# A change to a kernel

A Trainium2 kernel in raw Bass. Each change is traced through the code before it is run; then its result is given, and at the end why.

## The inputs

From the reference program:

~~~python
kernel_name = 'mk_adaln_ffn_d1_seqx_r8_fed4b7'
~~~

The reference program's inputs, by name, type and shape:

~~~text
x: float32 [32, 32, 512]
itok_B_2_6: int32 [32]
L0_cond_W_gate: float32 [1376, 512]
L0_cond_W_up: float32 [1376, 512]
L0_cond_W_down: float32 [512, 1376]
L0_cond_A_gate: float32 [1, 16, 16, 512]
L0_cond_B_gate: float32 [1, 16, 1376, 16]
L0_cond_A_up: float32 [1, 16, 16, 512]
L0_cond_B_up: float32 [1, 16, 1376, 16]
L0_cond_A_down: float32 [1, 16, 16, 1376]
L0_cond_B_down: float32 [1, 16, 512, 16]
L0_ffn_router_weight: float32 [64, 512]
L0_ffn_router_bias: float32 [64]
L0_ffn_expert_bias: float32 [64, 512]
~~~

## The kernel

This version passes the check below. Parts that the changes do not touch are left out, as marked.

~~~python
from contextlib import ExitStack
import concourse.bass as bass
from concourse import mybir
F32 = mybir.dt.float32
F32R = mybir.dt.float32r
I32 = mybir.dt.int32
ALU = mybir.AluOpType
ACT = mybir.ActivationFunctionType
AX_X = mybir.AxisListType.X
P = 128
SEQ = 32
RANK = 16
ADAPTERS = 16
H = 512
F = 1376
E = 64
BATCH = 32
TOKENS = BATCH * SEQ
HC = H // P
FC = -(-F // P)
ROWS = P // RANK
GT = ROWS * SEQ
BT = 512
BLOCKS = TOKENS // BT
assert BLOCKS == 2
GB = BT // GT
BB = BT // SEQ
GROUPS = BLOCKS * GB
TC = BT // P
MATS = 2
GU = MATS * P
A_GU = MATS * HC * RANK
# ... lines 33 to 38 left out
RS = 6
A_POOL = 7
LOWEST = -3.4028235e38
class Step:
    def __init__(self, blk, first, pair=None):
        run = 0 if pair is None else 2 * pair
        self.blk = blk
        self.known = first if pair is None else None
        self.j = first + run
        self.n = blk * FC + first + run
        self.slot = (blk * FC + first) % 2
        self.fills = (blk * FC + first) // 2 + 1 + (0 if pair is None else pair)
        self.first, self.pair = first, pair
    def shift(self, by):
        if self.known is not None and self.known + by >= FC:
            return Step(self.blk + 1, self.known + by - FC)
        return Step(self.blk, self.first + by, self.pair)
    def early(self):
        return self.known is not None and self.n < EARLY
    def reuses(self):
        return self.known is None or self.n >= 2
def steps(eng, blk, body, tail=None):
    head, tail = HEAD[blk], TAIL[blk] if tail is None else tail
    for j in range(head):
        body(Step(blk, j))
    with eng.Fori(0, (FC - head - tail) // 2, 1) as pair:
        body(Step(blk, head, pair))
        body(Step(blk, head + 1, pair))
    for j in range(FC - tail, FC):
        body(Step(blk, j))
T_ORDER = [(0, 0), (0, 1)]
for _b in range(BLOCKS):
# ... lines 71 to 76 stand in the diff
    with ctx:
        def sb(name, shape, dt=F32):
            return ctx.enter_context(nc.sbuf_tensor(name, shape, dt))
        def bank(name):
            return ctx.enter_context(nc.psum_tensor(name, [P, 512], F32))
        def sem(name):
            return ctx.enter_context(nc.semaphore(name))
        x_raw = sb("x_raw", [P, HC, BT])
        w_raw = [sb(f"w_raw{s}", [P, HC * GU + H]) for s in range(2)]
        b_raw = [sb(f"b_raw{s}", [P, GB, GU]) for s in range(2)]
        bd_raw = sb("bd_raw", [P, GB, H])
        a_raw = sb("a_raw", [P, BATCH, A_ROW])
        x_s = [[sb(f"x_{k}{b}", [P, HC, BT], F32R) for k in ("hi", "lo")] for b in range(BLOCKS)]
        w_s = [[sb(f"w_{k}{s}", [P, HC * GU + H], F32R) for k in ("hi", "lo")] for s in range(2)]
        b_s = [[sb(f"b_{k}{s}", [P, GB, GU], F32R) for k in ("hi", "lo")] for s in range(2)]
        ad_s = [[sb(f"ad_{k}{s}", [P, BB * RANK], F32R) for k in ("hi", "lo")] for s in range(2)]
        bd_s = [sb(f"bd_{k}", [P, GB, H], F32R) for k in ("hi", "lo")]
        agu_s = [sb(f"agu_{k}", [P, MATS * HC, BB * RANK], F32R) for k in ("hi", "lo")]
        t_s = [[sb(f"t{m}_{k}", [P, BT], F32R) for k in ("hi", "lo")] for m in range(3)]
        act_s = [[sb(f"act_{k}{s}", [P, BT], F32R) for k in ("hi", "lo")] for s in range(2)]
        t_f = sb("t_f", [P, BT])
        silu = sb("silu", [P, BT])
        act_f = sb("act_f", [P, BT])
        down = sb("down", [P, HC, BT])
        logits = sb("logits", [P, TC, E])
        probs = sb("probs", [P, TC, E])
        rest = sb("rest", [P, TC, E])
        row_sum = sb("row_sum", [P, TC])
        row_inv = sb("row_inv", [P, TC])
        top8 = sb("top8", [P, TC, 8])
        w_t = sb("w_t", [2 * E, BT], F32R)
        wsum = sb("wsum", [P, BT])
        ebias = down[:, 0, :]
        mask = sb("mask", [P, GT + P])
        block_diag = mask[:, 0:GT]
        ident = mask[:, GT:GT + P]
        ident_r = sb("ident_r", [P, P], F32R)
        ones = sb("ones", [2 * E, P], F32R)
        wr = sb("wr", [P, HC, E])
        rbias = sb("rbias", [1, E])
        ebias_hi = sb("ebias_hi", [2 * E, H], F32R)
        ebias_lo = sb("ebias_lo", [E, H], F32R)
# ... lines 119 to 124 left out
        gate_ps = bank("gate_ps")
        up_ps = bank("up_ps")
        down_ps = [bank(f"down_ps{h}") for h in range(HC)]
        td_ps = bank("td_ps")
        aux_ps = bank("aux_ps")
# ... lines 130 to 140 left out
        x_loaded = [sem(f"x_loaded{b}") for b in range(BLOCKS)]
# ... lines 142 to 145 left out
        a_loaded = [sem(f"a_loaded{b}") for b in range(BLOCKS)]
# ... lines 147 to 162 left out
        d_lo = sem("d_lo")
        bd_hi = sem("bd_hi")
        bd_lo = sem("bd_lo")
        t_masked = sem("t_masked")
        t_hi = sem("t_hi")
        t_lo = sem("t_lo")
# ... lines 169 to 171 left out
        down_done = sem("down_done")
        td_done = sem("td_done")
# ... lines 174 to 176 left out
        act_lo = sem("act_lo")
        block_done = sem("block_done")
        down_v = sem("down_v")
        down_a = sem("down_a")
        logits_done = sem("logits_done")
        router_step = sem("router_step")
        exp_done = sem("exp_done")
        weights_done = sem("weights_done")
        wt_done = sem("wt_done")
        wt_hi = sem("wt_hi")
        wt_lo = sem("wt_lo")
        wsum_done = sem("wsum_done")
        wsum_copied = sem("wsum_copied")
        scaled_v = sem("scaled_v")
        scaled_p = sem("scaled_p")
        added_v = sem("added_v")
        added_p = sem("added_p")
        mix_done = sem("mix_done")
        mixed = sem("mixed")
        stored = sem("stored")
        def raw(tile):
            return tile.bitcast(F32)
        block = ctx.enter_context(nc.Block())
        @block.sync
        def _(sp):
            sp.dma_start(adapter_sb[:, :], adapter).then_inc(adapter_loaded, 16)
            sp.dma_start(x_raw[:, 0:1, :], x_t[:, 0:1, 0:BT]).then_inc(x_first, 16)
            def w_row(j):
                return w_in[bass.ds(j, 1), :, :].rearrange("a p n -> (a p) n")
            def load_w(st):
                if st.reuses():
                    sp.wait_ge(d_lo, st.n - 1)
                sp.dma_start(w_raw[st.slot][:, :], w_row(st.j)).then_inc(w_loaded[st.slot], 16)
# ... lines 210 to 215 left out
            sp.dma_start(w_raw[0][:, 0:HC * GU], w_in[0, :, 0:HC * GU]).then_inc(gu_early[0], 16)
            sp.dma_start(rows_sb[:, :], adapter_rows).then_inc(rows_loaded, 16)
            sp.dma_start(lane_sb[:, :], lane).then_inc(rows_loaded, 16)
            sp.dma_start(x_raw[:, 1:, :], x_t[:, 1:, 0:BT]).then_inc(x_loaded[0], 16)
            sp.dma_start(w_raw[1][:, 0:HC * GU], w_in[1, :, 0:HC * GU]).then_inc(gu_early[1], 16)
            sp.wait_ge(adapter_loaded, 16)
# ... lines 222 to 224 left out
            sp.dma_start(mask[:, :], masks).then_inc(mask_loaded, 16)
            sp.dma_start(w_raw[0][:, HC * GU:], w_in[0, :, HC * GU:]).then_inc(w_loaded[0], 16)
            sp.wait_ge(early_lo, HC)
            sp.dma_start(w_raw[0][:, 0:HC * GU], w_in[2, :, 0:HC * GU]).then_inc(gu_early[2], 16)
            sp.dma_start(w_raw[1][:, HC * GU:], w_in[1, :, HC * GU:]).then_inc(w_loaded[1], 16)
            for dst, src in ((wr[:, :, :], router_t), (rbias[:, :], router_bias), (ebias[0:E, :], expert_bias),
                             (ebias[E:2 * E, :], expert_bias)):
                sp.dma_start(dst, src).then_inc(small_loaded, 16)
            sp.wait_ge(d_lo, 1)
            sp.dma_start(w_raw[0][:, HC * GU:], w_in[2, :, HC * GU:]).then_inc(w_loaded[0], 16)
            sp.dma_start(x_raw[:, :, :], x_t[:, :, BT:2 * BT]).then_inc(x_loaded[1], 16)
            with sp.Fori(0, (FC - 3) // 2, 1) as pair:
                load_w(Step(0, 3, pair))
                load_w(Step(0, 4, pair))
                load_a(BB + 4 * pair, 4, a_loaded[1])
            load_w(Step(1, 0))
            sp.wait_ge(x_lo, 1)
            sp.dma_start(x_raw[:, :, :], x_t[:, :, 0:BT]).then_inc(x_again, 16)
# ... lines 243 to 254 stand in the diff
            pool.wait_ge(step_ready, 1)
            def gather_b(st):
                if st.reuses():
                    pool.wait_ge(gu_lo, st.n - 1)
                at = idx[st.slot]
                if st.known is not None and st.known < 2:
                    nc.gpsimd.tensor_scalar(at[:, :], idx_base[:, st.blk * GB:(st.blk + 1) * GB], st.known * ADAPTERS * RANK,
                                            None, ALU.add).then_inc(idx_step, 1)
                else:
                    nc.gpsimd.tensor_tensor(at[:, :], at[:, :], two_chunks[:, :], ALU.add).then_inc(idx_step, 1)
                pool.wait_ge(idx_step, st.n + 1)
                pool.sem_inc(idx_taken, 1)
                for g in range(GB):
                    pool.indirect_dma_start(b_raw[st.slot][:, g, :], None, b_tab[:, :],
                                            bass.IndirectOffsetOnAxis(ap=at[:, g:g + 1], axis=0)).then_inc(b_loaded[st.slot], 16)
            def load_a(start, count):
                which = [pool.value_load(adapter_sb[0:1, bass.ds(start + k, 1)], min_val=0, max_val=ADAPTERS - 1)
                         for k in range(count)]
# ... lines 273 to 280 stand in the diff
            pool.wait_ge(idx_ready, 2)
            def body(st):
                gather_b(st)
                if st.known == 1:
                    if st.blk:
                        pool.wait_ge(bd_lo, st.blk)
                    for g in range(GB):
                        col = st.blk * GB + g
# ... lines 289 to 309 stand in the diff
            return a_raw[:, blk * BB:(blk + 1) * BB, bass.ds(A_GU + j * RANK, RANK)]
        def a_gu_of(blk, g):
            at = a_raw[:, blk * BB + g * ROWS:blk * BB + (g + 1) * ROWS, 0:A_GU]
# ... lines 313 to 318 stand in the diff
            return down_ps[3] if st.known == 1 and st.blk == 0 else up_ps
        @block.scalar
        def _(act):
            def split_agu(blk):
                if blk:
                    act.wait_ge(a_loaded[blk], 16 * BB)
                    act.wait_ge(t_done, 2 * blk)
                for g in range(GB):
# ... lines 327 to 331 left out
                    act_copy(agu_at(0, g), a_gu_of(blk, g)).then_inc(agu_hi, 1)
            def split_gu(st):
                s, n = st.slot, st.n
                if st.reuses():
                    act.wait_ge(up_done, n - 1)
                if not st.early():
                    act.wait_ge(w_loaded[s], 16 * st.fills)
                    act_copy(w_s[s][0][:, 0:HC * GU], w_raw[s][:, 0:HC * GU])
                act.wait_ge(b_loaded[s], 16 * GB * st.fills)
                act_copy(b_s[s][0][:, :, :], b_raw[s][:, :, :]).then_inc(gu_hi, 1)
            def split_d(st):
                s, n = st.slot, st.n
                act.wait_ge(w_loaded[s], 16 * st.fills)
                if st.reuses():
                    act.wait_ge(down_done, n - 1)
                act_copy(w_s[s][0][:, HC * GU:], w_raw[s][:, HC * GU:])
                act_copy(ad_s[s][0][:, :].rearrange("p (b r) -> p b r", r=RANK), a_down_of(st.blk, st.j)).then_inc(d_hi, 1)
# ... lines 349 to 363 stand in the diff
            def act_head(st):
                act.wait_ge(mul_done, st.n + 1)
                act_copy(act_s[st.slot][0][:, :], act_f[:, :]).then_inc(act_hi, 1)
            act.wait_ge(ones_ready, 1)
            nc.scalar.activation(silu[0:1, 0:1], raw(ones[0:1, 0:1]), ACT.Silu)
            act.wait_ge(x_first, 16)
            for c in range(HC):
                if c == 1:
                    act.wait_ge(x_loaded[0], 16)
                act_copy(x_s[0][0][:, c, :], x_raw[:, c, :])
                if c == 0:
                    act.wait_ge(gu_early[0], 16)
                act_copy(w_s[0][0][:, c * GU:(c + 1) * GU], w_raw[0][:, c * GU:(c + 1) * GU]).then_inc(early_hi, 1)
            act.wait_ge(gu_early[1], 16)
            act_copy(w_s[1][0][:, 0:HC * GU], w_raw[1][:, 0:HC * GU]).then_inc(early_hi, 1)
            split_agu(0)
            split_gu(Step(0, 0))
            split_d(Step(0, 0))
            act.wait_ge(gu_early[2], 16)
            act.wait_ge(early_used, 1)
            act_copy(w_s[0][0][:, 0:HC * GU], w_raw[0][:, 0:HC * GU]).then_inc(early_hi, 1)
            t_head(0, 0)
            split_gu(Step(0, 1))
            t_head(0, 1)
            gated(Step(0, 0))
            split_gu(Step(0, 2))
            split_d(Step(0, 1))
            act_head(Step(0, 0))
            gated(Step(0, 1))
            act_head(Step(0, 1))
            for blk in range(BLOCKS):
                def body(st):
# ... lines 396 to 402 stand in the diff
                    if not (st.known == FC - 1 or st.known == 2 and not st.blk):
                        split_gu(st.shift(1))
                    gated(st)
                    act_head(st)
                    if st.blk == 0 and st.known == 2:
                        act.wait_ge(x_loaded[1], 16)
                        act_copy(x_s[1][0][:, :, :], x_raw[:, :, :]).then_inc(x_hi, 1)
                        act.wait_ge(small_loaded, 64)
                        act.wait_ge(mask_loaded, 16)
                        act_copy(ebias_hi[:, :], ebias[:, :]).then_inc(ebias_hi_done, 1)
                        act_copy(ident_r[:, :], ident).then_inc(ident_ready, 1)
                    if st.known == 2:
                        act.wait_ge(bd_loaded, 16 * GB * (st.blk + 1))
                        if st.blk:
# ... lines 417 to 438 stand in the diff
                return nc.vector.tensor_tensor(dst, src, raw(head), ALU.subtract)
            def split_agu(blk):
                for g in range(GB):
                    dve.wait_ge(agu_hi, GB * blk + g + 1)
                    sub(agu_at(1, g), a_gu_of(blk, g), agu_at(0, g)).then_inc(agu_lo, 1)
            def split_gu(st):
                s = st.slot
                dve.wait_ge(gu_hi, st.n + 1)
                if not st.early():
                    sub(w_s[s][1][:, 0:HC * GU], w_raw[s][:, 0:HC * GU], w_s[s][0][:, 0:HC * GU])
                sub(b_s[s][1][:, :, :], b_raw[s][:, :, :], b_s[s][0][:, :, :]).then_inc(gu_lo, 1)
            def split_d(st):
                s = st.slot
                dve.wait_ge(d_hi, st.n + 1)
                sub(w_s[s][1][:, HC * GU:], w_raw[s][:, HC * GU:], w_s[s][0][:, HC * GU:])
                view = [t[:, :].rearrange("p (b r) -> p b r", r=RANK) for t in ad_s[s]]
                sub(view[1], a_down_of(st.blk, st.j), view[0]).then_inc(d_lo, 1)
# ... lines 456 to 496 stand in the diff
                if st.known is None or st.n >= 1:
                    dve.wait_ge(act_lo, st.n)
                nc.vector.tensor_tensor(act_f[:, :], up_bank(st)[:, :], silu[:, :], ALU.mult).then_inc(mul_done, 1)
            def act_rest(st):
                dve.wait_ge(act_hi, st.n + 1)
                sub(act_s[st.slot][1][:, :], act_f[:, :], act_s[st.slot][0][:, :]).then_inc(act_lo, 1)
            nc.vector.memset(raw(ones[:, :]), 1.0).then_inc(ones_ready, 1)
            dve.wait_ge(rows_loaded, 32)
            nc.vector.tensor_scalar(rows_sb[:, :], rows_sb[:, :], RANK, None, ALU.mult).then_inc(idx_ready, 1)
            dve.wait_ge(idx_ready, 1)
            nc.vector.tensor_tensor(idx_base[:, :], rows_sb[:, :], lane_sb[:, :].to_broadcast([P, GROUPS]), ALU.add).then_inc(idx_ready, 1)
            for c in range(HC):
                dve.wait_ge(early_hi, c + 1)
                sub(x_s[0][1][:, c, :], x_raw[:, c, :], x_s[0][0][:, c, :])
                at = slice(c * GU, (c + 1) * GU)
                sub(w_s[0][1][:, at], w_raw[0][:, at], w_s[0][0][:, at]).then_inc(early_lo, 1)
            dve.wait_ge(early_hi, HC + 1)
            sub(w_s[1][1][:, 0:HC * GU], w_raw[1][:, 0:HC * GU], w_s[1][0][:, 0:HC * GU]).then_inc(early_lo, 1)
# ... lines 515 to 518 left out
            sub(w_s[0][1][:, 0:HC * GU], w_raw[0][:, 0:HC * GU], w_s[0][0][:, 0:HC * GU]).then_inc(early_lo, 1)
            dve.wait_ge(mask_loaded, 16)
            dve.wait_ge(t_done, 1)
            t_split(ax_ps[0], 0, 0)
            split_gu(Step(0, 1))
            dve.wait_ge(t_done, 2)
            t_split(ax_ps[1], 0, 1)
            split_gu(Step(0, 2))
            gated(Step(0, 0))
            split_d(Step(0, 1))
            act_rest(Step(0, 0))
            gated(Step(0, 1))
            act_rest(Step(0, 1))
            for blk in range(BLOCKS):
                def body(st):
# ... lines 534 to 549 stand in the diff
                        dve.wait_ge(x_hi, 1)
                        sub(x_s[1][1][:, :, :], x_raw[:, :, :], x_s[1][0][:, :, :]).then_inc(x_lo, 1)
                        dve.wait_ge(ebias_hi_done, 1)
                        sub(ebias_lo[:, :], ebias[0:E, :], ebias_hi[0:E, :]).then_inc(ebias_lo_done, 1)
                    if st.known == 2:
# ... lines 555 to 590 stand in the diff
                pe.matmul(out, w[0], x[0], start=start, stop=False, skip_group_check=True)
                pe.matmul(out, w[0], x[1], start=False, stop=False, skip_group_check=True)
                return pe.matmul(out, w[1], x[0], start=False, stop=stop, skip_group_check=True)
            def both(pair, *at):
                return [t[at] for t in pair]
            ALLP = slice(None)
            def a_x_group(blk, m, g, out):
                for c in range(HC):
                    last = three(out[:, g * GT:(g + 1) * GT],
                                 both(agu_s, ALLP, m * HC + c, slice(g * P, (g + 1) * P)),
                                 both(x_s[blk], ALLP, c, slice(g * GT, (g + 1) * GT)),
                                 start=(c == 0), stop=(c == HC - 1))
                return last
            def a_x(blk, m):
                pe.wait_ge(agu_lo, GB * (blk + 1))
                pe.wait_ge(x_lo, blk)
                pe.wait_ge(t_masked, t_count(blk - 1, (0, 2)[m]))
                for g in range(GB):
                    last = a_x_group(blk, m, g, ax_ps[m])
                last.then_inc(t_done, 1)
            def w_x(blk, m, s, out, c):
                at = c * GU + m * P
                return three(out[:, :], both(w_s[s], ALLP, slice(at, at + P)), both(x_s[blk], ALLP, c, ALLP), start=(c == 0))
            def b_a_x(m, s, out):
                for g in range(GB):
                    cols = slice(g * GT, (g + 1) * GT)
                    last = three(out[:, cols], both(b_s[s], ALLP, g, slice(m * P, (m + 1) * P)), both(t_s[m], ALLP, cols),
# ... lines 618 to 627 left out
            def gate(st):
# ... lines 629 to 632 left out
                if st.known == 0:
                    pe.wait_ge(t_lo, t_count(st.blk, 1))
                pe.wait_ge(silu_done, before(st))
                project(st, 0, gate_ps).then_inc(gate_done, 1)
            def up(st):
                pe.wait_ge(mul_done, before(st))
                project(st, 1, up_ps).then_inc(up_done, 1)
            def first_steps():
                def w_parts(j, chunks):
                    st = Step(0, j)
                    for c in chunks:
                        pe.wait_ge(early_lo, (c if j == 0 else HC) + 1)
                        w_x(0, 0, st.slot, gate_bank(st), c)
                        last = w_x(0, 1, st.slot, up_bank(st), c)
                        if j == 0 and c == HC - 1:
                            last.then_inc(early_used, 1)
                def b_part(j, m):
                    st = Step(0, j)
                    pe.wait_ge(t_lo, t_count(0, m))
                    pe.wait_ge(gu_lo, j + 1)
                    b_a_x(m, st.slot, (gate_bank, up_bank)[m](st)).then_inc((gate_done, up_done)[m], 1)
                w_parts(0, range(HC))
                w_parts(1, range(HC - 2))
                for g in range(GB):
                    pe.wait_ge(agu_lo, g + 1)
                    for m in range(MATS):
                        last = a_x_group(0, m, g, ax_ps[m])
                        if g == GB - 1:
                            last.then_inc(t_done, 1)
                w_parts(1, range(HC - 2, HC - 1))
                b_part(0, 0)
                w_parts(1, range(HC - 1, HC))
                b_part(1, 0)
                b_part(0, 1)
                b_part(1, 1)
            def down_step(st):
                s = st.slot
                pe.wait_ge(d_lo, st.n + 1)
# ... lines 671 to 678 stand in the diff
                          start=first and g == 0).then_inc(td_done, 1)
                for h in range(HC):
# ... lines 681 to 726 stand in the diff
                    if st.blk == 0 and st.known in (0, 1):
# ... lines 728 to 741 stand in the diff
                        down_step(Step(0, 0))
# ... lines 743 to 767 stand in the diff
    from concourse import mybir as mb
    from concourse.bass_utils import run_bass_kernel_spmd
    pre = "L0_cond_"
    get = {k: np.ascontiguousarray(v) for k, v in inputs.items()}
    pad = FC * P
    def hidden_major(w, width):
        out = np.zeros(w.shape[:-1] + (width,), w.dtype)
# ... lines 775 to 777 left out
    gu = np.stack([hidden_major(get[pre + k].T, pad).reshape(HC, P, FC, P) for k in ("W_gate", "W_up")])
    gu = gu.transpose(3, 2, 1, 0, 4).reshape(FC, P, HC * GU)
    wd = hidden_major(get[pre + "W_down"], pad).T.reshape(FC, P, H)
# ... lines 781 to 789 left out
    b_down = get[pre + "B_down"][0].transpose(0, 2, 1).reshape(ADAPTERS * RANK, H)
# ... lines 791 to 803 left out
    out = nc.dram_tensor("out_t", (P, HC, TOKENS), mb.dt.float32, kind="ExternalOutput").ap()
    build(nc, out_t=out, **args)
    got = run_bass_kernel_spmd(nc, [arrays], core_ids=[0]).results[0]["out_t"]
    return got.transpose(2, 1, 0).reshape(BATCH, SEQ, H)
~~~

## The check

Each version is built for the chip and then run in the instruction-level simulator with its race detector on. The run must end, and the outputs must be finite and agree with the reference within bounds. A version can fail by a data race, a semaphore race, a deadlock, NaN or inf, wrong values, a read of memory that it has not written, or a refusal by the build. The simulator fills memory that was never written with NaN and refuses most reads of bytes that still belong to an earlier tile.

## Change 1, to the kernel above

~~~diff
--- before.py
+++ after.py
@@ -71,6 +71,20 @@
     T_ORDER += [(_b, 2)] + [(_b + 1, m) for m in range(MATS) if _b + 1 < BLOCKS]
 def t_count(blk, m):
     return T_ORDER.index((blk, m)) + 1
+class Part:
+    def __init__(self, at, blk, start, tokens):
+        self.at = at
+        self.blk = blk
+        self.cols = slice(start, start + tokens)
+        self.chunks = range(start // P, (start + tokens) // P)
+        self.span = slice(start // P, (start + tokens) // P)
+        self.turned = TC * blk + start // P
+        self.last = blk == BLOCKS - 1
+    def copied(self, h):
+        if self.last:
+            return 0, HC // 2 + HC * (self.at - 1) + h + 1
+        return h % 2, h // 2 + 1
+PARTS = [Part(0, 0, 0, BT)] + [Part(1 + g, 1, g * GT, GT) for g in range(GB)]
 def build(nc, x_t, adapter, adapter_rows, lane, masks, w_in, a_tab, b_tab, b_down_tab, router_t, router_bias,
           expert_bias, out_t):
     ctx = ExitStack()
@@ -243,12 +257,13 @@
             with sp.Fori(0, (FC - 1) // 2, 1) as pair:
                 load_w(Step(1, 1, pair))
                 load_w(Step(1, 2, pair))
-            for blk in range(BLOCKS):
-                result = down if blk == BLOCKS - 1 else x_raw
+            for part in PARTS:
+                result = down if part.last else x_raw
+                out_cols = slice(part.blk * BT + part.cols.start, part.blk * BT + part.cols.stop)
                 for h in range(HC):
-                    sp.wait_ge(mixed, blk * HC + h + 1)
-                    sp.dma_start(out_t[:, h:h + 1, blk * BT:(blk + 1) * BT], result[:, h:h + 1, :]).then_inc(stored, 16)
-            sp.wait_ge(stored, BLOCKS * HC * 16)
+                    sp.wait_ge(mixed, part.at * HC + h + 1)
+                    sp.dma_start(out_t[:, h:h + 1, out_cols], result[:, h:h + 1, part.cols]).then_inc(stored, 16)
+            sp.wait_ge(stored, len(PARTS) * HC * 16)
         @block.gpsimd
         def _(pool):
             nc.gpsimd.memset(two_chunks[:, :], 2 * ADAPTERS * RANK).then_inc(step_ready, 1)
@@ -273,8 +288,9 @@
                 for k in range(count):
                     pool.dma_start(a_raw[:, bass.ds(start + k, 1), :].rearrange("p b n -> p (b n)"),
                                    a_tab[bass.ds(which[k], 1), :, :].rearrange("a p n -> (a p) n")).then_inc(a_loaded_p, 16)
-            def scale_rows(blk, h):
-                nc.gpsimd.tensor_tensor(down[:, h, :], down[:, h, :], wsum[:, :], ALU.mult).then_inc(scaled_p, 1)
+            def scale_rows(part, h):
+                rows = down[:, h, part.cols]
+                nc.gpsimd.tensor_tensor(rows, rows, wsum[:, part.cols], ALU.mult).then_inc(scaled_p, 1)
             pool.wait_ge(adapter_loaded, 16)
             load_a(BB - A_POOL, 4)
             load_a(BB - A_POOL + 4, A_POOL - 4)
@@ -289,21 +305,21 @@
                         pool.indirect_dma_start(bd_raw[:, g, :], None, b_down_tab[:, :],
                                                 bass.IndirectOffsetOnAxis(ap=idx_base[:, col:col + 1], axis=0)).then_inc(bd_loaded, 16)
                 if st.blk and st.known == 4:
-                    pool.wait_ge(wsum_copied, st.blk)
-                    pool.wait_ge(down_a, 2 * st.blk)
-                    pool.wait_ge(down_v, 2 * st.blk)
+                    pool.wait_ge(wsum_copied, 1)
+                    pool.wait_ge(down_a, HC // 2)
+                    pool.wait_ge(down_v, HC // 2)
                     pool.wait_ge(x_again, 16)
                     for h in range(HC):
-                        scale_rows(st.blk - 1, h)
+                        scale_rows(PARTS[0], h)
                         pool.wait_ge(scaled_p, h + 1)
                         nc.gpsimd.tensor_tensor(x_raw[:, h, :], x_raw[:, h, :], down[:, h, :], ALU.add).then_inc(added_p, 1)
             for blk in range(BLOCKS):
                 steps(pool, blk, body, tail=0)
-            pool.wait_ge(wsum_copied, BLOCKS)
-            pool.wait_ge(down_a, 2 * BLOCKS)
-            pool.wait_ge(down_v, 2 * BLOCKS)
-            for h in (2, 3):
-                scale_rows(BLOCKS - 1, h)
+            for part in PARTS[1:]:
+                pool.wait_ge(wsum_copied, part.at + 1)
+                pool.wait_ge(down_a, part.copied(HC - 1)[1])
+                for h in range(0 if part.at == 1 else 2, HC):
+                    scale_rows(part, h)
         def act_copy(dst, src):
             return nc.scalar.activation(dst, src, ACT.Copy)
         def a_down_of(blk, j):
@@ -313,6 +329,12 @@
             return at.rearrange("p b (c r) -> p c b r", r=RANK)
         def agu_at(k, g):
             return agu_s[k][:, :, g * P:(g + 1) * P].rearrange("p c (b r) -> p c b r", r=RANK)
+        def by_chunk(bank):
+            return bank[:, 0:TC * E].rearrange("p (t e) -> p t e", e=E)
+        def sums_of(part):
+            return by_chunk((aux_ps, gate_ps, td_ps)[part.at])
+        def wsum_bank(part):
+            return up_ps if part.last else aux_ps
         def gate_bank(st):
             return down_ps[2] if st.known == 1 and st.blk == 0 else gate_ps
         def up_bank(st):
@@ -349,15 +371,19 @@
             def t_head(blk, m):
                 act.wait_ge(t_masked, t_count(blk, m))
                 act_copy(t_s[m][0][:, :], t_f[:, :]).then_inc(t_hi, 1)
-            def router_exp(blk):
-                act.wait_ge(router_step, RS * blk + 3)
-                nc.scalar.activation(probs[:, :, :], logits[:, :, :], ACT.Exp).then_inc(exp_done, 1)
-            def head_wt(blk):
-                act.wait_ge(wt_done, blk + 1)
-                act_copy(w_t[0:E, :], aux_ps[0:E, :]).then_inc(wt_hi, 1)
-            def copy_wsum(blk):
-                act.wait_ge(wsum_done, blk + 1)
-                act_copy(wsum[:, :], (aux_ps if blk < BLOCKS - 1 else td_ps)[:, :]).then_inc(wsum_copied, 1)
+            def router_exp(part):
+                act.wait_ge(router_step, RS * part.at + 2)
+                nc.scalar.activation(probs[:, part.span, :], logits[:, part.span, :], ACT.Exp).then_inc(exp_done, 1)
+            def head_wt(part):
+                act.wait_ge(wt_done, part.at + 1)
+                act_copy(w_t[0:E, part.cols], aux_ps[0:E, part.cols]).then_inc(wt_hi, 1)
+            def copy_wsum(part):
+                act.wait_ge(wsum_done, part.at + 1)
+                act_copy(wsum[:, part.cols], wsum_bank(part)[:, part.cols]).then_inc(wsum_copied, 1)
+            def copy_down(part, rows):
+                for h in rows:
+                    act.wait_ge(block_done, HC * part.at + h + 1)
+                    act_copy(down[:, h, part.cols], down_ps[h][:, part.cols]).then_inc(down_a, 1)
             def gated(st):
                 act.wait_ge(gate_done, st.n + 1)
                 nc.scalar.activation(silu[:, :], gate_bank(st)[:, :], ACT.Silu).then_inc(silu_done, 1)
@@ -396,7 +422,7 @@
                     if st.blk == 0 and st.known in (0, 1):
                         return
                     if st.blk and st.known == 2:
-                        copy_wsum(st.blk - 1)
+                        copy_wsum(PARTS[0])
                     if st.blk == 0 and st.known == 2:
                         split_gu(st.shift(1))
                     split_d(st)
@@ -417,22 +443,25 @@
                             act.wait_ge(block_done, HC * st.blk)
                         act_copy(bd_s[0][:, :, :], bd_raw[:, :, :]).then_inc(bd_hi, 1)
                     if st.blk and st.known == 0:
-                        router_exp(st.blk - 1)
+                        router_exp(PARTS[0])
                     if st.blk and st.known == 1:
-                        head_wt(st.blk - 1)
+                        head_wt(PARTS[0])
                 steps(act, blk, body)
                 if blk + 1 < BLOCKS:
                     split_agu(blk + 1)
-                t_head(blk, 2)
-                if blk + 1 < BLOCKS:
-                    t_head(blk + 1, 0)
-                    t_head(blk + 1, 1)
-                for h in (0, 2):
-                    act.wait_ge(block_done, HC * blk + h + 1)
-                    act_copy(down[:, h, :], down_ps[h][:, :]).then_inc(down_a, 1)
-            router_exp(BLOCKS - 1)
-            head_wt(BLOCKS - 1)
-            copy_wsum(BLOCKS - 1)
+                    t_head(blk, 2)
+                    for m in range(MATS):
+                        t_head(blk + 1, m)
+                    copy_down(PARTS[0], (0, 2))
+            t_head(BLOCKS - 1, 2)
+            copy_down(PARTS[1], range(HC))
+            router_exp(PARTS[1])
+            copy_down(PARTS[2], range(HC))
+            head_wt(PARTS[1])
+            copy_wsum(PARTS[1])
+            router_exp(PARTS[2])
+            head_wt(PARTS[2])
+            copy_wsum(PARTS[2])
         @block.vector
         def _(dve):
             def sub(dst, src, head):
@@ -456,41 +485,55 @@
             def t_split(src, blk, m):
                 if t_count(blk, m) > 1:
                     dve.wait_ge(t_lo, t_count(blk, m) - 1)
-                by_group = [t[:, :].rearrange("p (g n) -> p g n", g=GB) for t in (t_f, src)]
+                by_group = [t[:, :].rearrange("p (g n) -> p g n", n=GT) for t in (t_f, src)]
                 diag = block_diag.rearrange("p (o n) -> p o n", o=1).to_broadcast([P, GB, GT])
                 nc.vector.tensor_tensor(by_group[0], by_group[1], diag, ALU.mult).then_inc(t_masked, 1)
                 dve.wait_ge(t_hi, t_count(blk, m))
                 sub(t_s[m][1][:, :], t_f[:, :], t_s[m][0][:, :]).then_inc(t_lo, 1)
-            def router(blk):
-                base = RS * blk
-                sums = aux_ps[:, 0:TC * E].rearrange("p (c e) -> p c e", e=E)
-                dve.wait_ge(logits_done, blk + 1)
-                for c in range(TC):
+            def router(part):
+                base = RS * part.at
+                sums = sums_of(part)
+                dve.wait_ge(logits_done, part.at + 1)
+                for c in part.chunks:
                     last = nc.vector.max(top8[:, c, :], sums[:, c, :])
                 last.then_inc(router_step, 1)
                 dve.wait_ge(router_step, base + 1)
-                nc.vector.tensor_tensor(logits[:, :, :], sums, top8[:, :, 0:1].to_broadcast([P, TC, E]),
+                nc.vector.tensor_tensor(logits[:, part.span, :], sums[:, part.span, :],
+                                        top8[:, part.span, 0:1].to_broadcast([P, len(part.chunks), E]),
                                         ALU.subtract).then_inc(router_step, 1)
-                for c in range(TC):
+                for c in part.chunks:
                     last = nc.vector.match_replace(rest[:, c, :], top8[:, c, :], sums[:, c, :], LOWEST)
                 last.then_inc(router_step, 1)
                 dve.wait_ge(router_step, base + 3)
-                nc.vector.tensor_tensor(rest[:, :, :], sums, rest[:, :, :], ALU.not_equal).then_inc(router_step, 1)
-                dve.wait_ge(exp_done, blk + 1)
-                nc.vector.tensor_reduce(row_sum[:, :], probs[:, :, :], AX_X, ALU.add).then_inc(router_step, 1)
+                nc.vector.tensor_tensor(rest[:, part.span, :], sums[:, part.span, :], rest[:, part.span, :],
+                                        ALU.not_equal).then_inc(router_step, 1)
+                dve.wait_ge(exp_done, part.at + 1)
+                nc.vector.tensor_reduce(row_sum[:, part.span], probs[:, part.span, :], AX_X, ALU.add).then_inc(router_step, 1)
                 dve.wait_ge(router_step, base + 5)
-                nc.vector.reciprocal(row_inv[:, :], row_sum[:, :]).then_inc(router_step, 1)
+                nc.vector.reciprocal(row_inv[:, part.span], row_sum[:, part.span]).then_inc(router_step, 1)
                 dve.wait_ge(router_step, base + RS)
-                for c in range(TC):
+                for c in part.chunks:
                     nc.vector.scalar_tensor_tensor(probs[:, c, :], probs[:, c, :], row_inv[:, c:c + 1], rest[:, c, :],
                                                    ALU.mult, ALU.mult).then_inc(weights_done, 1)
-            def rest_wt(blk):
-                dve.wait_ge(wt_hi, blk + 1)
-                nc.vector.tensor_tensor(w_t[E:2 * E, :], aux_ps[0:E, :], raw(w_t[0:E, :]), ALU.subtract).then_inc(wt_lo, 1)
-            def mix(blk, h):
-                dve.wait_ge(mix_done, blk * HC + h + 1)
+            def rest_wt(part):
+                dve.wait_ge(wt_hi, part.at + 1)
+                nc.vector.tensor_tensor(w_t[E:2 * E, part.cols], aux_ps[0:E, part.cols], raw(w_t[0:E, part.cols]),
+                                        ALU.subtract).then_inc(wt_lo, 1)
+            def mix(h):
+                dve.wait_ge(mix_done, h + 1)
                 dve.wait_ge(added_p, h + 1)
                 nc.vector.tensor_tensor(x_raw[:, h, :], aux_ps[:, :], x_raw[:, h, :], ALU.add).then_inc(mixed, 1)
+            def mix_last(part, rows):
+                for h in rows:
+                    dve.wait_ge(mix_done, HC * part.at + h + 1)
+                    at = down[:, h, part.cols]
+                    if part.at == 2 and h < 2:
+                        dve.wait_ge(wsum_done, len(PARTS) + 1)
+                        nc.vector.tensor_tensor(at, gate_ps[:, part.cols], at, ALU.mult).then_inc(scaled_v, 1)
+                        dve.wait_ge(scaled_v, h + 1)
+                    else:
+                        dve.wait_ge(scaled_p, HC + h + 1 if part.at == 1 else 2 * HC + h - 1)
+                    nc.vector.tensor_tensor(at, down_ps[h][:, part.cols], at, ALU.add).then_inc(mixed, 1)
             def gated(st):
                 dve.wait_ge(silu_done, st.n + 1)
                 dve.wait_ge(up_done, st.n + 1)
@@ -534,16 +577,16 @@
                     if st.blk == 0 and st.known in (0, 1):
                         return
                     if st.blk and st.known == 3:
-                        mix(st.blk - 1, 2)
+                        mix(2)
                     if st.blk == 0 and st.known == 2:
                         split_gu(st.shift(1))
                     split_d(st)
                     if not (st.known == FC - 1 or st.known == 2 and not st.blk):
                         split_gu(st.shift(1))
                     if st.blk and st.known == 2:
-                        mix(st.blk - 1, 0)
+                        mix(0)
                     if st.blk and st.known == 3:
-                        mix(st.blk - 1, 3)
+                        mix(3)
                     gated(st)
                     act_rest(st)
                     if st.blk == 0 and st.known == 2:
@@ -555,36 +598,32 @@
                         dve.wait_ge(bd_hi, st.blk + 1)
                         sub(bd_s[1][:, :, :], bd_raw[:, :, :], bd_s[0][:, :, :]).then_inc(bd_lo, 1)
                     if st.blk and st.known == 0:
-                        router(st.blk - 1)
+                        router(PARTS[0])
                     if st.blk and st.known == 1:
-                        rest_wt(st.blk - 1)
+                        rest_wt(PARTS[0])
                     if st.blk and st.known == 2:
-                        mix(st.blk - 1, 1)
+                        mix(1)
                 steps(dve, blk, body)
                 if blk + 1 < BLOCKS:
                     split_agu(blk + 1)
-                dve.wait_ge(td_done, GB * FC * (blk + 1))
-                t_split(td_ps, blk, 2)
-                if blk + 1 < BLOCKS:
+                    dve.wait_ge(td_done, GB * FC * (blk + 1))
+                    t_split(td_ps, blk, 2)
                     for m in range(MATS):
                         dve.wait_ge(t_done, MATS * (blk + 1) + m + 1)
                         t_split(ax_ps[m], blk + 1, m)
-                for h in (1, 3):
-                    dve.wait_ge(block_done, HC * blk + h + 1)
-                    nc.vector.tensor_copy(down[:, h, :], down_ps[h][:, :]).then_inc(down_v, 1)
-            blk = BLOCKS - 1
-            router(blk)
-            rest_wt(blk)
-            dve.wait_ge(wsum_copied, BLOCKS)
-            dve.wait_ge(down_a, 2 * BLOCKS)
-            for h in range(HC):
-                if h < 2:
-                    nc.vector.tensor_tensor(down[:, h, :], down[:, h, :], wsum[:, :], ALU.mult).then_inc(scaled_v, 1)
-                    dve.wait_ge(scaled_v, h + 1)
-                else:
-                    dve.wait_ge(scaled_p, HC * blk + h - 1)
-                dve.wait_ge(mix_done, HC * blk + h + 1)
-                nc.vector.tensor_tensor(down[:, h, :], down_ps[h][:, :], down[:, h, :], ALU.add).then_inc(mixed, 1)
+                    for h in (1, 3):
+                        dve.wait_ge(block_done, h + 1)
+                        nc.vector.tensor_copy(down[:, h, :], down_ps[h][:, :]).then_inc(down_v, 1)
+            dve.wait_ge(td_done, GB * FC * BLOCKS)
+            t_split(td_ps, BLOCKS - 1, 2)
+            router(PARTS[1])
+            rest_wt(PARTS[1])
+            router(PARTS[2])
+            dve.wait_ge(down_a, PARTS[2].copied(HC - 1)[1])
+            mix_last(PARTS[1], range(2))
+            rest_wt(PARTS[2])
+            mix_last(PARTS[1], range(2, HC))
+            mix_last(PARTS[2], range(HC))
         @block.tensor
         def _(pe):
             def three(out, w, x, start=False, stop=False):
@@ -671,8 +710,8 @@
                 pe.wait_ge(act_lo, st.n + 1)
                 first = st.known == 0
                 if first and st.blk:
-                    pe.wait_ge(down_v, 2 * st.blk)
-                    pe.wait_ge(down_a, 2 * st.blk)
+                    pe.wait_ge(down_v, HC // 2)
+                    pe.wait_ge(down_a, HC // 2)
                 for g in range(GB):
                     cols = slice(g * GT, (g + 1) * GT)
                     three(td_ps[:, cols], both(ad_s[s], ALLP, slice(g * P, (g + 1) * P)), both(act_s[s], ALLP, cols),
@@ -681,46 +720,60 @@
                     at = HC * GU + h * P
                     last = three(down_ps[h][:, :], both(w_s[s], ALLP, slice(at, at + P)), both(act_s[s], ALLP, ALLP), start=first)
                 last.then_inc(down_done, 1)
-            def b_down(blk):
-                pe.wait_ge(bd_lo, blk + 1)
-                pe.wait_ge(t_lo, t_count(blk, 2))
+            def b_down(part, groups):
+                pe.wait_ge(bd_lo, part.blk + 1)
+                pe.wait_ge(t_lo, t_count(part.blk, 2))
                 for h in range(HC):
-                    for g in range(GB):
+                    if part.at == 2:
+                        pe.wait_ge(down_a, PARTS[1].copied(h)[1])
+                    for g in groups:
                         cols = slice(g * GT, (g + 1) * GT)
                         last = three(down_ps[h][:, cols], both(bd_s, ALLP, g, slice(h * P, (h + 1) * P)), both(t_s[2], ALLP, cols),
                                      stop=True)
                     last.then_inc(block_done, 1)
-            def router_logits(blk):
+            def router_logits(part):
+                sums = sums_of(part)
                 pe.wait_ge(small_loaded, 64)
                 pe.wait_ge(ones_ready, 1)
-                pe.matmul(aux_ps[:, 0:TC * E].rearrange("p (t e) -> p t e", e=E), raw(ones[0:1, :]), rbias[:, :].rearrange("a (o e) -> a o e", o=1).to_broadcast([1, TC, E]),
+                pe.matmul(sums[:, part.span, :], raw(ones[0:1, :]),
+                          rbias[:, :].rearrange("a (o e) -> a o e", o=1).to_broadcast([1, len(part.chunks), E]),
                           start=True, stop=False, skip_group_check=True)
                 for c in range(HC):
-                    pe.wait_ge((down_a, down_v)[c % 2], 2 * blk + c // 2 + 1)
-                    for t in range(TC):
-                        last = pe.matmul(aux_ps[:, t * E:(t + 1) * E], down[:, c, t * P:(t + 1) * P], wr[:, c, :],
+                    engine, count = part.copied(c)
+                    pe.wait_ge((down_a, down_v)[engine], count)
+                    for t in part.chunks:
+                        last = pe.matmul(sums[:, t, :], down[:, c, t * P:(t + 1) * P], wr[:, c, :],
                                          start=False, stop=(c == HC - 1), skip_group_check=True)
                 last.then_inc(logits_done, 1)
-            def turn_weights(blk):
-                for t in range(TC):
-                    pe.wait_ge(weights_done, TC * blk + t + 1)
+            def turn_weights(part):
+                for k, t in enumerate(part.chunks):
+                    pe.wait_ge(weights_done, part.turned + k + 1)
                     last = pe.transpose(aux_ps[0:E, t * P:(t + 1) * P], probs[:, t, :], ident)
                 last.then_inc(wt_done, 1)
-            def weight_sums(blk, out):
-                pe.wait_ge(wt_lo, blk + 1)
-                pe.matmul(out[:, :], ones[:, :], w_t[:, :], start=True, stop=True).then_inc(wsum_done, 1)
-            def bias_mix(h, out, start):
-                cols = slice(h * P, (h + 1) * P)
-                pe.matmul(out[:, :], ebias_hi[:, cols], w_t[:, :], start=start, stop=False, skip_group_check=True)
-                pe.matmul(out[:, :], ebias_lo[:, cols], w_t[0:E, :], start=False, stop=True,
+            def weight_sums(part):
+                pe.wait_ge(wt_lo, part.at + 1)
+                if part.at == 2:
+                    pe.wait_ge(wsum_copied, part.at)
+                for out in (wsum_bank(part), gate_ps)[:2 if part.at == 2 else 1]:
+                    pe.matmul(out[:, part.cols], ones[:, :], w_t[:, part.cols], start=True, stop=True).then_inc(wsum_done, 1)
+            def bias_mix(part, h, out, start):
+                at = slice(h * P, (h + 1) * P)
+                pe.matmul(out[:, part.cols], ebias_hi[:, at], w_t[:, part.cols], start=start, stop=False, skip_group_check=True)
+                pe.matmul(out[:, part.cols], ebias_lo[:, at], w_t[0:E, part.cols], start=False, stop=True,
                           skip_group_check=True).then_inc(mix_done, 1)
-            def mix_earlier(blk, h):
+            def mix_earlier(h):
                 if h == 0:
-                    pe.wait_ge(wsum_copied, blk + 1)
+                    pe.wait_ge(wsum_copied, 1)
                     pe.wait_ge(ebias_lo_done, 1)
                 else:
-                    pe.wait_ge(mixed, blk * HC + h)
-                bias_mix(h, aux_ps, True)
+                    pe.wait_ge(mixed, h)
+                bias_mix(PARTS[0], h, aux_ps, True)
+            def x_onto(rows):
+                for h in rows:
+                    pe.wait_ge(down_a, PARTS[2].copied(h)[1])
+                    for k in range(2):
+                        pe.matmul(down_ps[h][:, :], ident_r[:, :], x_s[BLOCKS - 1][k][:, h, :],
+                                  start=(k == 0), stop=False, skip_group_check=True)
             first_steps()
             for blk in range(BLOCKS):
                 def body(st):
@@ -728,14 +781,14 @@
                         return
                     gate(st)
                     if st.blk and st.known in (2, 3):
-                        mix_earlier(st.blk - 1, 0 if st.known == 2 else 3)
+                        mix_earlier(0 if st.known == 2 else 3)
                     up(st)
                     if st.blk and st.known == 0:
-                        router_logits(st.blk - 1)
+                        router_logits(PARTS[0])
                     if st.blk and st.known == 1:
-                        turn_weights(st.blk - 1)
+                        turn_weights(PARTS[0])
                     if st.blk and st.known == 2:
-                        mix_earlier(st.blk - 1, 1)
+                        mix_earlier(1)
                     if st.blk == 0 and st.known == 2:
                         pe.wait_ge(silu_done, 2)
                         pe.wait_ge(mul_done, 2)
@@ -743,25 +796,32 @@
                     if st.known != 0:
                         down_step(st.shift(-1))
                     if st.blk and st.known == 1:
-                        weight_sums(st.blk - 1, aux_ps)
+                        weight_sums(PARTS[0])
                     if st.blk and st.known == 2:
-                        mix_earlier(st.blk - 1, 2)
+                        mix_earlier(2)
                 steps(pe, blk, body, tail=0)
                 down_step(Step(blk, FC - 1))
                 if blk + 1 < BLOCKS:
                     for m in range(MATS):
                         a_x(blk + 1, m)
-                b_down(blk)
-            blk = BLOCKS - 1
-            router_logits(blk)
+                    b_down(PARTS[0], range(GB))
+            first, second = PARTS[1:]
+            b_down(first, (0,))
+            router_logits(first)
+            b_down(second, (1,))
             pe.wait_ge(ident_ready, 1)
+            x_onto((0, 1))
+            turn_weights(first)
+            router_logits(second)
+            x_onto((2, 3))
+            weight_sums(first)
             for h in range(HC):
-                pe.matmul(down_ps[h][:, :], ident_r[:, :], x_s[blk][0][:, h, :], start=True, stop=False, skip_group_check=True)
-                pe.matmul(down_ps[h][:, :], ident_r[:, :], x_s[blk][1][:, h, :], start=False, stop=False, skip_group_check=True)
-            turn_weights(blk)
-            weight_sums(blk, td_ps)
+                bias_mix(first, h, down_ps[h], False)
+            turn_weights(second)
+            weight_sums(second)
             for h in range(HC):
-                bias_mix(h, down_ps[h], False)
+                pe.wait_ge(mixed, HC * first.at + h + 1)
+                bias_mix(second, h, down_ps[h], False)
 def kernel(**inputs):
     import numpy as np
     import concourse.bacc as bacc
~~~

### Trace

1. Hunks in order.
- `Part`, `PARTS`: part 0 is block 0, columns 0:512; part 1 is block 1, columns 0:256, chunks 0-1, `turned` 4; part 2 is columns 256:512, chunks 2-3, `turned` 6. `copied(h)`: part 1 gives 3+h, part 2 gives 7+h on `down_a`.
- SP: stores per part on `mixed`; `stored` total 192.
- Pool: `scale_rows(part, h)`; part 1 scales h=0..3, part 2 h=2,3.
- `sums_of`: `aux_ps`, `gate_ps`, `td_ps`; `wsum_bank`: `up_ps` for parts 1 and 2.
- ACT: `router_exp` waits `RS * part.at + 2` (was +3); `copy_down`; new tail.
- DVE: `router` and `rest_wt` per part; `mix_last`; new tail; `n=GT` view.
- PE: `b_down` per group, `router_logits`, `turn_weights`, `weight_sums` (second matmul into `gate_ps` for part 2), `x_onto`, new tail.

2. Counts. `block_done`: 4, 8, 12. `down_a`: 2, then 3..6, then 7..10. `scaled_p`: 4, then 5..8, then 9, 10. `mix_last` waits 5+h for part 1, and `2 * HC + h - 1` = 9, 10 for part 2 with h=2,3. `weights_done`: 4, 6, 8, matching `turned + k + 1`. `wsum_done`: 1, 2, 3 (`up_ps`), 4 (`gate_ps`); `len(PARTS) + 1` = 4. `mixed` reaches 12. All totals are reachable, each from one engine.

3. Deadlock, PE tail in order. `b_down(first)` gives 5..8, ACT copies to `down_a` 6, `router_logits(first)` follows. `b_down(second)` waits 3+h and gives 9..12. ACT meanwhile needs `router_step` 8 for `router_exp(PARTS[1])`; DVE reaches it after `logits_done` 2. ACT then copies to 10, which frees `x_onto`. `turn_weights(first)` needs `weights_done` 6, which needs `exp_done` 2, already given. `router(PARTS[2])` needs `logits_done` 3, then `exp_done` 3. ACT reaches `router_exp(PARTS[2])` after `copy_wsum(PARTS[1])`, which needs `wsum_done` 2, which needs `wt_lo` 2 from `rest_wt(PARTS[1])`, issued before `router(PARTS[2])`. `turn_weights(second)` needs 8, issued before any `mix_last`. `mix_last(PARTS[1], range(2))` needs `mix_done` 5, 6, issued before `turn_weights(second)`. No cycle forms.

4. The earlier Exp. At count base+2 the subtract into `logits` is complete, and Exp touches only `logits` and `probs` in SBUF. The `match_replace` behind it reads PSUM sums and `top8` and writes `rest`. Part 2's Exp writes `probs[:, 2:4]` while PE reads `probs[:, 0:2]`; ACT has also passed `wt_done` 2 by then. These accesses are disjoint.

5. `down_ps[h]` against ACT copies. The Trainium skill's page "PSUM — Partial Sum Buffer" states that two engines on one bank and quadrant collide even at disjoint columns. `b_down(second)` writes bank h only after `pe.wait_ge(down_a, PARTS[1].copied(h)[1])`. `x_onto` waits 7+h, which covers both copies of bank h. Its `start=(k == 0)` sets bits on all 512 columns, so both `bias_mix(..., False)` calls accumulate. Part 2's `bias_mix` waits `mixed` 5+h, so DVE's read of bank h for part 1 is done. DVE's part 2 read waits `mix_done` 9+h. The four banks are guarded.

6. `gate_ps` as part 1 sums. Its last ACT reader is the final `gated`. PE has waited `act_lo` 22 in the last `down_step`, which follows Silu through `mul_done` and `act_hi`. `router(PARTS[1])` reads it after `logits_done` 2. The later rewrite in `weight_sums(second)` follows `wt_lo` 3, and PE has already waited `weights_done` 6, which follows `router_step` 12. DVE's read in `mix_last` waits `wsum_done` 4 and is the only PSUM input of that instruction.

7. `td_ps` as part 2 sums. The last reader is `t_split(td_ps, 1, 2)`, ordered before PE by `pe.wait_ge(t_lo, t_count(part.blk, 2))` = 6. `sums[:, 2:4, :]` is columns 128:256. The bias matmul clears the bank's bits and writes those columns; the rest accumulate.

8. `up_ps`. The last `mul_done` read precedes `act_lo` 22. Part 2's matmul waits `wsum_copied` 2, so ACT's part 1 copy is finished. ACT's part 2 copy waits `wsum_done` 3 while PE writes `gate_ps`, another bank.

9. `aux_ps`. `turn_weights(first)` writes columns 0:256 after `weights_done` 6, long after block 0's `mix(3)` on DVE. `head_wt(PARTS[1])` waits `wt_done` 2; `rest_wt` waits `wt_hi` 2. Can `turn_weights(second)` write the bank during those reads? `weight_sums(first)` stands before it with `pe.wait_ge(wt_lo, part.at + 1)` = 2, which closes both readers. Part 2 repeats the chain with 3.

10. Pool scaling `down` in place against PE's router reads. Part 1: Pool waits `wsum_copied` 2, after `wsum_done` 2, a matmul issued after `router_logits(first)`. The page "TensorE: Matmul & The Clock Gate" states that matmuls end in program order. Part 2: Pool waits `wsum_copied` 3 and DVE waits `wsum_done` 4, both after `router_logits(second)`. `mix_last` for part 2 h<2 reads `down` after `dve.wait_ge(down_a, 10)`. For the other rows Pool's `down_a` wait precedes `scaled_p`. Pool's rows are disjoint between its consecutive instructions.

11. `copy_down(PARTS[1])` overwrites `down[:, h, 0:256]`. Block 0's readers are Pool's scale and add, finished at `added_p` 4. DVE's `mix(3)` waited for that in step 3 of block 1. Later `act_lo` counts lead to `block_done` 5, which ACT waits on. For h=1,3 the writer changes from DVE to ACT, and the earlier DVE copy is ordered by the same chain. Block 0's stores read `x_raw`, not `down`.

12. `wsum` and `w_t`. `copy_wsum(PARTS[1])` follows Pool's block 0 reads by the chain of step 11. `copy_wsum(PARTS[2])` writes columns 256:512 while Pool may read 0:256. `head_wt(PARTS[2])` writes `w_t[0:E, 256:512]` after `wt_done` 3; part 1's matmuls read 0:256. Block 0's `bias_mix` reads precede `wt_done` 2 in matmul order.

13. Shapes and legality. `n=GT` on 512 columns gives g=2, the same view. The broadcast `[1, 2, E]` matches `sums[:, part.span, :]`, shape [128, 2, 64]. Pool touches SBUF only. `part.span` and `part.cols` are plain slices. `(wsum_bank(part), gate_ps)[:1]` gives one matmul for parts 0 and 1. No tensor or semaphore is added. The definition of `ax_ps` is left out.

14. Stores. `mixed` runs 5,6 then 7,8 (part 1), then 9..12 (part 2), matching `part.at * HC + h + 1`. Each store reads `down[:, h, part.cols]`, which nothing writes after its add. Output columns are 512:768 and 768:1024. Each result is `down * wsum + x + bias mix`, as before.

15. No fault was found in the printed lines. The riskiest new access is `turn_weights(second)` writing `aux_ps` near part 1's readers, closed by the `wt_lo` 2 wait in `weight_sums(first)`. Next is `b_down(second)` into banks ACT reads, closed by the `down_a` 3+h wait. The forecast is a pass.

Verdict before the run: it passes the check (chance of passing: 77 in 100).

### Result

The version passed the check.

## Why change 1 passed

A near version failed with a data race:

~~~text
PsumBankConflict: PSUM bank conflict (core 0): DVE READ(td_ps) and the earlier PE WRITE(td_ps) both use PSUM bank 6, partitions 0-31, and nothing orders them: the earlier instruction is PE instruction #1326 and engine DVE is only synchronized with PE instructions through #1323.
Prior Instruction I-2369 :  PE Matmult out=[dt.float32@td_ps_set+256:[[512, 128], [1, 256]]] in=[dt.float32r@act_hi1_set+256:[[512, 128], [1, 256]], dt.float32r@ad_lo1_set+128:[[256, 128], [1, 128]]] start_tensor_calc=False stop_tensor_calc=False tile_size=(128, 128) tile_position=(0, 0)  update:S[td_done]++1
[cut]
~~~

From that version to this one (the hunks that bear on the fault; 8 others are left out):

~~~diff
--- before.py
+++ after.py
@@ -484,14 +483,12 @@
                 view = [t[:, :].rearrange("p (b r) -> p b r", r=RANK) for t in ad_s[s]]
                 sub(view[1], a_down_of(st.blk, st.j), view[0]).then_inc(d_lo, 1)
-            def t_split(src, blk, m, g=None):
-                groups, count = (range(GB), t_count(blk, m)) if g is None else (range(g, g + 1), t_count(blk, m) + g)
-                cols = slice(groups[0] * GT, (groups[-1] + 1) * GT)
-                if count > 1:
-                    dve.wait_ge(t_lo, count - 1)
-                by_group = [t[:, cols].rearrange("p (g n) -> p g n", n=GT) for t in (t_f, src)]
-                diag = block_diag.rearrange("p (o n) -> p o n", o=1).to_broadcast([P, len(groups), GT])
+            def t_split(src, blk, m):
+                if t_count(blk, m) > 1:
+                    dve.wait_ge(t_lo, t_count(blk, m) - 1)
+                by_group = [t[:, :].rearrange("p (g n) -> p g n", n=GT) for t in (t_f, src)]
+                diag = block_diag.rearrange("p (o n) -> p o n", o=1).to_broadcast([P, GB, GT])
                 nc.vector.tensor_tensor(by_group[0], by_group[1], diag, ALU.mult).then_inc(t_masked, 1)
-                dve.wait_ge(t_hi, count)
-                sub(t_s[m][1][:, cols], t_f[:, cols], t_s[m][0][:, cols]).then_inc(t_lo, 1)
+                dve.wait_ge(t_hi, t_count(blk, m))
+                sub(t_s[m][1][:, :], t_f[:, :], t_s[m][0][:, :]).then_inc(t_lo, 1)
             def router(part):
                 base = RS * part.at
@@ -617,7 +615,6 @@
                         dve.wait_ge(block_done, h + 1)
                         nc.vector.tensor_copy(down[:, h, :], down_ps[h][:, :]).then_inc(down_v, 1)
-            for g in range(GB):
-                dve.wait_ge(td_done, GB * FC * BLOCKS - GB + g + 1)
-                t_split(td_ps, BLOCKS - 1, 2, g)
+            dve.wait_ge(td_done, GB * FC * BLOCKS)
+            t_split(td_ps, BLOCKS - 1, 2)
             router(PARTS[1])
             rest_wt(PARTS[1])
@@ -708,16 +705,6 @@
                 b_part(0, 1)
                 b_part(1, 1)
-            def td(st, groups, first):
-                for g in groups:
-                    cols = slice(g * GT, (g + 1) * GT)
-                    three(td_ps[:, cols], both(ad_s[st.slot], ALLP, slice(g * P, (g + 1) * P)), both(act_s[st.slot], ALLP, cols),
-                          start=first and g == 0).then_inc(td_done, 1)
-            def w_down(st, cols, first):
-                for h in range(HC):
-                    at = HC * GU + h * P
-                    last = three(down_ps[h][:, cols], both(w_s[st.slot], ALLP, slice(at, at + P)), both(act_s[st.slot], ALLP, cols),
-                                 start=first)
-                return last
             def down_step(st):
+                s = st.slot
                 pe.wait_ge(d_lo, st.n + 1)
                 pe.wait_ge(act_lo, st.n + 1)
~~~

The tail splits block 1 into column halves that share PSUM banks, so every cross-engine access has to be ordered per bank. The rule is in the Trainium skill's page "PSUM — Partial Sum Buffer": two engines on one bank and quadrant collide even at disjoint columns. The message applies the same rule.

The near version broke it on `td_ps`. With GB = 2, FC = 11 and BLOCKS = 2, `td_done` ends at 44, one increment per group. Its wait `GB * FC * BLOCKS - GB + g + 1` gives 43 for g = 0, so `t_split` could read `td_ps` columns 0:256 while PE still wrote columns 256:512. The message's writer I-2369 fits. Its output is `td_ps_set+256` and its inputs are `act_hi1` and `ad_lo1`: the third matmul of `three`, slot 1 of step n = 21, updating `td_done`. DVE was synchronized through #1323 and the writer is #1326, one `three` later. The message names the reader only as a DVE read of `td_ps`; in the printed lines the read behind the wait for 43 is the `block_diag` multiply for g = 0.

This version keeps `dve.wait_ge(td_done, GB * FC * BLOCKS)`, which is 44, before one whole-bank `t_split`. The bank's reuse for part 2's sums follows `t_lo` 6 in `b_down`. The simulator pass settles nothing about the chip.

The trace in hindsight. Steps 5 to 9 decided it by ordering each PSUM bank as a whole. Step 7 checked only PE's reuse of `td_ps` after `t_lo` 6. No step counted `td_done` or named the wait for 44, which the near version lacked before its first read of the bank.

Step 9, "writes columns 0:256 after `weights_done` 6": columns 0:128 are written after 5, columns 128:256 after 6.

Step 11, "Block 0's readers are Pool's scale and add": `router_logits(PARTS[0])` on PE also reads `down`; ACT's wait on `block_done` 5 orders it, since matmuls end in program order.

Step 13 noted that `ax_ps` is left out, and step 11 placed `mix(3)` without the left-out `HEAD`; the pass shows no simulator conflict from either.

To carry over. When a tail is split into column halves of one PSUM bank, check each bank in both directions: a reader's wait must cover the last matmul that can be in flight into that bank, not only the one that writes its own columns, and the next writer must wait for every reader.
